# A change to a kernel

A Trainium2 kernel in raw Bass. Each change is traced through the code before it is run; then its result is given, and at the end why.

## The inputs

The reference program's inputs, by name, type and shape:

~~~text
L0_attn_x: float32 [4, 512, 128]
L0_attn_norm_w: float32 [128]
L0_attn_Wq: float32 [128, 128]
L0_attn_Wk: float32 [128, 128]
L0_attn_Wv: float32 [128, 128]
L0_attn_Wbeta: float32 [8, 128]
L0_attn_bbeta: float32 [8]
L0_attn_Wig: float32 [8, 128]
L0_attn_big: float32 [8]
L0_attn_Wog: float32 [8, 128]
L0_attn_bog: float32 [8]
L0_attn_Wout: float32 [128, 128]
L0_attn_bout: float32 [128]
L0_ffn_weight: float32 [128, 128]
L0_ffn_aux_weight1: float32 [128, 128]
L0_ffn_aux_weight2: float32 [128, 128]
L0_ffn_bias: float32 [128]
L1_attn_weight: float32 [2048, 128]
L1_ffn_router_w: float32 [128, 8]
L1_ffn_router_b: float32 [8]
L1_ffn_w1: float32 [8, 128, 512]
L1_ffn_b1: float32 [8, 512]
L1_ffn_w2: float32 [8, 512, 128]
L1_ffn_b2: float32 [8, 128]
L1_ffn_game_emb: float32 [8, 128]
L2_attn_w_qkv: float32 [128, 384]
L2_attn_wo: float32 [128, 128]
L2_attn_lambda_q1: float32 [8]
L2_attn_lambda_q2: float32 [8]
L2_attn_lambda_k1: float32 [8]
L2_attn_lambda_k2: float32 [8]
L2_attn_norm_w: float32 [16, 8]
L2_ffn_router_w: float32 [8, 128]
L2_ffn_w1: float32 [8, 128, 512]
L2_ffn_w2: float32 [8, 512, 128]
L3_attn_Wq: float32 [128, 128]
L3_attn_Wk: float32 [128, 128]
L3_attn_Wv: float32 [128, 128]
L3_attn_norm_w: float32 [8, 16]
L3_attn_Wo: float32 [128, 128]
L3_attn_bo: float32 [128]
L3_attn_diff_weight: float32 []
L3_ffn_gate_w: float32 [128, 8]
L3_ffn_w1: float32 [8, 128, 64]
L3_ffn_w2: float32 [8, 64, 128]
L3_ffn_w3: float32 [8, 128, 64]
~~~

## The kernel

This version passes the check below. Parts that the changes do not touch are left out, as marked.

~~~python
from contextlib import ExitStack
import numpy as np
import concourse.bass as bass
from concourse import mybir
F32 = mybir.dt.float32
BF16 = mybir.dt.bfloat16
ALU = mybir.AluOpType
ACT = mybir.ActivationFunctionType
AX = mybir.AxisListType.X
P = 128
B, L, C = 4, 512, 128
NT = B * L // P
TB = L // P
# ... lines 14 to 24 left out
        self.sem = ctx.enter_context(nc.semaphore(name))
# ... lines 26 to 33 left out
class Chain:
    def __init__(self, eng, signal, base=0):
        self.eng, self.counted, self.base, self.n = eng, signal, base, 0
    def link(self, ins):
        self.n += 1
        ins.then_inc(self.counted.sem, 1)
        self.eng.wait_ge(self.counted.sem, self.counted.at(self.base + self.n))
PARTS = [(0, 0), (0, 1), (1, 0), (0, 2), (2, 0), (1, 1)]
def split_masks(width, dims):
    slots = P // width
# ... lines 44 to 54 left out
def stack_weights(wq, wk, width, dims):
    slots = P // width
# ... lines 57 to 99 left out
class Kernel:
    def __init__(self, nc, ctx, a, out):
# ... lines 102 to 106 left out
        self.nT = sb("nT", [P, NT * P])
# ... lines 108 to 112 left out
        self.psum = ctx.enter_context(nc.psum_tensor("psum", [P, 8, 512], F32))
        self.banks = [self.psum[:, i, :] for i in range(8)]
# ... lines 115 to 147 left out
    def normalise(self, rms=False, sync=None):
        nc, X, N, nT, rs, mv = self.nc, self.X, self.N, self.nT, self.rs, self.mv
# ... lines 150 to 154 left out
        with nc.Block() as block:
# ... lines 156 to 158 left out
            def _(dve):
# ... lines 160 to 166 left out
                dve.tensor_scalar(rs[:, 0, :], mv[:, :, 1], LN_EPS, None, ALU.add).then_inc(variance.sem, 1)
                dve.wait_ge(root.sem, root.at(1))
                ch.link(dve.reciprocal(rs[:, 2, :], rs[:, 1, :]))
                if rms:
                    ch.link(dve.tensor_tensor(rs[:, 3, :], mv[:, :, 1], rs[:, 2, :], ALU.mult))
                    ch.link(dve.tensor_tensor(rs[:, 3, :], rs[:, 3, :], rs[:, 2, :], ALU.mult))
                    dve.tensor_scalar(rs[:, 0, :], rs[:, 3, :], 1e-6, None, ALU.add).then_inc(variance.sem, 1)
# ... lines 174 to 176 left out
                for t in range(NT):
                    ins = dve.tensor_scalar(N[:, t, :], X[:, t, :], mv[:, t, 0:1], rs[:, 2, t:t + 1],
                                            ALU.subtract, ALU.mult)
                    if t % TB == TB - 1:
                        ins.then_inc(rows.sem, 1)
# ... lines 182 to 201 left out
    def ffn0(self):
        nc, a = self.nc, self.a
        wload = self.semaphore_of("ffn0_weights")
        first = wload.start == 0
# ... lines 206 to 220 left out
        w, banks, X, y = self.f0w, self.banks, self.X, self.f0y
        with nc.Block() as block:
# ... lines 223 to 237 left out
            def _(dve):
# ... lines 239 to 243 left out
                for b in range(B):
                    dve.wait_ge(lin.sem, lin.at(b + 1))
                    dve.tensor_tensor(y[:, b * TB:(b + 1) * TB, :], banks[b][:].rearrange("p (t c) -> p t c", t=TB),
                                      self.f0bias[:].unsqueeze(1).broadcast_to([P, TB, P]),
                                      ALU.add).then_inc(biased.sem, 1)
# ... lines 249 to 263 left out
    def gla(self):
        nc, a, X, nT, banks, psum = self.nc, self.a, self.X, self.nT, self.banks, self.psum
# ... lines 266 to 315 left out
        def load(sp):
            for dst, name in arrays:
                sp.dma_start(dst[:], a[name]).then_inc(loaded.sem, 16)
# ... lines 319 to 323 left out
        S = {n: self.semaphore_of(f"gla_{n}") for n in names + loop_names}
# ... lines 325 to 382 left out
        with nc.Block() as block:
            @block.gpsimd
            def _(pool):
                def early(c, b):
                    p = b % 2
                    pool.wait_ge(S["proj"].sem, S["proj"].at(c * B + max(b - 1, 0)))
                    pool.tensor_copy(HS[:, p, :], nT[:, bass.ds(c * P + b * L, P)]).then_inc(S["tile"].sem, 1)
# ... lines 390 to 474 left out
            def _(dve):
                def early(c, b):
# ... lines 477 to 492 left out
                    dve.tensor_tensor(QK[:, p, :], T1[:], T2[:], ALU.add).then_inc(S["rot"].sem, 1)
                with dve.Fori(0, TB) as c:
                    ch = Chain(dve, S["ystep"], c * 2 * B)
                    early(c, 0)
                    for b in range(B):
# ... lines 498 to 515 left out
                        dve.scalar_tensor_tensor(out=M[:, b, :], in0=M[:, b, :],
                                                 scalar=MD[:, bass.ds(c + b * TB, 1)], in1=UM[:],
                                                 op0=ALU.mult, op1=ALU.add).then_inc(S["state"].sem, 1)
                        dve.wait_ge(S["outp"].sem, S["outp"].at(n + 1))
                        xt = tile(X, c, b).rearrange("p o c -> p (o c)")
                        dve.tensor_tensor(xt, banks[7][:, 0:C], xt, ALU.add).then_inc(S["x"].sem, 1)
        stage.close()
    def route(self, kind, weights, bias, counted):
        nc, nT, rt, cw = self.nc, self.nT, self.rt, self.cw
# ... lines 525 to 532 left out
        with nc.Block() as block:
# ... lines 534 to 550 left out
            def _(dve):
# ... lines 552 to 566 left out
                else:
# ... lines 568 to 574 left out
                    ch.link(dve.scalar_tensor_tensor(out=v, in0=first, scalar=-4.0, in1=e, op0=ALU.mult, op1=ALU.add))
                    best_of(v, rt[:, 5])
                    ch.link(dve.tensor_tensor(first, first, rt[:, 5], ALU.add))
                    if kind == 3:
                        dve.tensor_tensor(cw[:], first, e, ALU.mult)
                    else:
                        ch.link(dve.tensor_tensor(first, first, e, ALU.mult))
                        ch.link(dve.tensor_reduce(best[:, :, 3], first, AX, ALU.add))
                        ch.link(dve.tensor_scalar(best[:, :, 4], best[:, :, 3], 1e-9, 2.0, ALU.add, ALU.mult))
                        ch.link(dve.reciprocal(best[:, :, 5], best[:, :, 4]))
# ... lines 585 to 591 left out
    def moe(self, kind):
        nc, a, X, nT, cw, banks = self.nc, self.a, self.X, self.nT, self.cw, self.banks
        rload = self.semaphore_of("moe_small")
        if rload.start == 0:
            self.mw1 = self.sb("mw1", [P, 2, HI])
            self.mw2 = self.sb("mw2", [P, 2, IT, P])
            self.mh = self.sb("mh", [P, 2, IT, L])
# ... lines 599 to 606 left out
        def load_small(sp):
            for dst, name in ((self.router[1], "router1"), (self.router[2], "router2"), (self.rbias, "rbias"),
                              (self.b1, "b1"), (self.b2, "b2"), (self.game, "game")):
                sp.dma_start(dst[:], a[name]).then_inc(rload.sem, 16)
# ... lines 611 to 615 left out
        S = {n: self.semaphore_of(f"moe_{n}") for n in names}
# ... lines 617 to 624 left out
        with nc.Block() as block:
# ... lines 626 to 639 left out
            def _(pe):
                def up(i, p, u):
                    n = (i * 2 + p) * U + u
                    for it in range(IT):
                        if u:
                            pe.wait_ge(S["gelu"].sem, n * IT + S["gelu"].at(it + 1 - IT))
                        pe.matmul(banks[it], self.mw1[:, p, it * P:(it + 1) * P], nT[:, u * L:(u + 1) * L],
# ... lines 647 to 692 left out
            def _(dve):
                with dve.Fori(0, E // 2) as i:
                    ch = Chain(dve, S["step"], i * 2 * U)
                    for p in range(2):
                        e = i * 2 + p
                        if one:
                            dve.wait_ge(S["gamed"].sem, e + S["gamed"].at(1))
                            dve.scalar_tensor_tensor(
                                out=self.b1e[:, p, :], in0=banks[6][:, 0:IT], scalar=0.1,
                                in1=self.b1[:, bass.ds(e, 1), :].rearrange("p e n -> p (e n)"),
                                op0=ALU.mult, op1=ALU.add).then_inc(S["bias"].sem, 1)
                        for u in range(U):
# ... lines 705 to 707 left out
                            if one:
                                ch.link(dve.tensor_tensor(self.my[:, u % 2], y,
                                                          self.b2[:, bass.ds(e, 1), :].broadcast_to([P, TB, P]),
                                                          ALU.add))
                                y = self.my[:, u % 2]
                            for j in range(TB):
                                t = u * TB + j
                                last = dve.scalar_tensor_tensor(
                                    out=X[:, t, :], in0=y[:, j, :], scalar=cw[:, t, bass.ds(e, 1)], in1=X[:, t, :],
                                    op0=ALU.mult, op1=ALU.add)
# ... lines 718 to 728 left out
    def ffn3(self):
        nc, a, X, nT, cw, banks = self.nc, self.a, self.X, self.nT, self.cw, self.banks
# ... lines 731 to 750 left out
        S = {n: self.semaphore_of(f"f3_{n}") for n in names}
# ... lines 752 to 754 left out
        def scores(t):
            return cw[:, bass.ds(t, 1), :].rearrange("p o e -> p (o e)").unsqueeze(2).broadcast_to([P, E, H3])
        def v(ap):
            return ap.rearrange("p (e n) -> p e n", e=E)
        with nc.Block() as block:
            @block.gpsimd
            def _(pool):
                with pool.Fori(0, M) as i:
                    for p in range(2):
                        pool.wait_ge(S["proj"].sem, i * 2 + S["proj"].at(0))
                        pool.tensor_copy(n_[:, p, :], nT[:, bass.ds((i * 2 + p) * P, P)]).then_inc(S["tile"].sem, 1)
# ... lines 766 to 796 left out
            def _(dve):
                with dve.Fori(0, M) as i:
                    ch = Chain(dve, S["step"], i * 2)
                    for p in range(2):
                        t = i * 2 + p
                        dve.wait_ge(S["proj"].sem, t + S["proj"].at(1))
                        for s in range(2):
                            last = dve.tensor_tensor(v(z[:, p, s, :]), v(banks[s]), scores(t), ALU.mult)
                        last.then_inc(S["z"].sem, 1)
                        dve.wait_ge(S["tanh"].sem, t + S["tanh"].at(1))
                        ch.link(dve.scalar_tensor_tensor(out=th[:, p, :], in0=th[:, p, :], scalar=1.0, in1=z[:, p, 0, :],
                                                         op0=ALU.add, op1=ALU.mult))
# ... lines 809 to 812 left out
                        dve.tensor_tensor(xt, banks[4][:, 0:P], xt, ALU.add).then_inc(S["x"].sem, 1)
        for x in S.values():
            x.passed(NT)
    def attention(self, kind):
        nc, a, X, N, nT, psum, banks = self.nc, self.a, self.X, self.N, self.nT, self.psum, self.banks
        width, dims = {1: (64, 8), 2: (32, 4), 3: (64, 8)}[kind]
        slots = P // width
        T = slots * TB
        GROUPS = 8
        GC = C // GROUPS
        heads_g = {1: 2, 2: 2, 3: 1}[kind]
        DV = C // (GROUPS * heads_g)
        peaks = kind != 1
# ... lines 826 to 829 left out
        masks = sb("masks", [P, 4 + 2 * slots])
        wst = sb("wst", [P, 2 * P])
        HIGH = sb("HIGH", [P, 2, L], BF16)
        REST = sb("REST", [P, 2, L])
        LOW = sb("LOW", [P, 2, L], BF16)
        KS = sb("KS", [P, L], BF16)
        QS = sb("QS", [P, B, L], BF16)
        KM = sb("KM", [P, B, slots, L], BF16)
        EX = sb("EX", [P, 2, slots, TB, L])
        aload = self.semaphore_of("at_load")
        aux = [(WS[:].rearrange("p g n -> p (g n)"), f"ws{kind}"), (masks[:], f"masks{kind}")]
        if kind == 1:
            WL = sb("WL", [P, NH1 * P])
            aux.append((WL[:], "wl1"))
            OT = sb("OT", [P, 2, L])
            SUMS = sb("SUMS", [P, 2, slots, TB])
            INV = sb("INV", [P, 2, slots, TB])
        else:
            V = sb("V", [P, NT, C])
            ON = sb("ON", [P, NT, C])
            VST = sb("VST", [P, 2, TB, 2, 32])
            OT = sb("OT", [P, L])
            QM = sb("QM", [P, 2, L], BF16)
            MAXI = sb("MAXI", [P, 2, TB, slots])
            NM = sb("NM", [P, TB, P], BF16)
            INV = sb("INV", [P, TB, slots])
            TMP = sb("TMP", [P, TB * slots, DV])
# ... lines 857 to 859 left out
            MIX = sb("MIX", [P, 4])
# ... lines 861 to 867 left out
            else:
                BO = sb("BO", [P, C])
                SEL = sb("SEL", [P, 2 * 32])
                aux += [(BO[:], "bo"), (SEL[:], "sel3"), (MIX[:, 0:1], "dw")]
        names = ("proj high rest low stack masked peak reduced negated placed shifted score exp value taken "
                 "gathered joined weights vstage step pstep vproj vready fixed").split()
        S = {n: self.semaphore_of(f"at_{n}") for n in names}
        def load(sp):
            for dst, name in aux:
                sp.dma_start(dst, a[name]).then_inc(aload.sem, 16)
# ... lines 878 to 880 left out
        if kind != 1:
            with nc.Block() as block:
                @block.tensor
                def _(pe):
                    for b in range(B):
                        for j in range(TB):
                            t = b * TB + j
                            last = pe.matmul(banks[b][:, j * P:(j + 1) * P], nT[:, t * P:(t + 1) * P], WV[:],
# ... lines 889 to 899 left out
                def _(dve):
# ... lines 901 to 903 left out
                    if kind == 2:
                        ch.link(dve.tensor_tensor(LSC[:], LAM[:, 0:2], LAM[:, 2:4], ALU.mult))
                        dve.tensor_reduce(LD[:], LSC[:], AX, ALU.add).then_inc(S["fixed"].sem, 1)
                        dve.wait_ge(S["vready"].sem, S["vready"].at(1))
                        ch.link(dve.tensor_tensor(MIX[:, 2:3], LD[:, 1:2], LD[:, 0:1], ALU.subtract))
                        ch.link(dve.tensor_scalar(MIX[:, 0:1], MIX[:, 2:3], -0.8, None, ALU.add))
                    else:
                        ch.link(dve.tensor_scalar(MIX[:, 1:2], MIX[:, 0:1], -1.0, 1.0, ALU.mult, ALU.add))
                        ch.link(dve.tensor_scalar(MIX[:, 0:1], MIX[:, 0:1], -1.0, None, ALU.mult))
                    ch.link(dve.memset(VST[:, :, :, :, DV:DV + 1], 1.0))
# ... lines 914 to 918 left out
        class Item:
            def __init__(self, G, b, off, first, last):
                self.real = not (first and b + off < 0) and not (last and b + off >= B)
# ... lines 922 to 924 left out
                self.first4 = first and b + off < B
            def count(self, name, per, done):
                v = self.G * (B * per) + (self.b * per + done + S[name].start)
                return v
        def drive(eng, step, before=None):
            if before:
                before()
            for b in range(B):
                step(0, b, True, False)
            with eng.Fori(1, GROUPS - 1) as G:
                for b in range(B):
                    step(G, b, False, False)
            for b in range(B):
# ... lines 938 to 944 stand in the diff
        with nc.Block() as block:
            @block.gpsimd
            def _(pool):
                def weights(it):
                    if not it.first:
                        pool.wait_ge(S["proj"].sem, it.count("proj", 2, 0))
                    pool.tensor_copy(wst[:], WS[:, bass.ds(it.G, 1), :].rearrange("p g n -> p (g n)")
                                     ).then_inc(S["weights"].sem, 1)
                def parts(it):
                    for s in range(2):
                        pool.wait_ge(S["rest"].sem, it.count("rest", 2, s + 1))
                        pool.tensor_tensor(LOW[:, s, :], REST[:, s, :],
                                           masks[:, 2 * s + 1:2 * s + 2].broadcast_to([P, L]), ALU.mult
                                           ).then_inc(S["low"].sem, 1)
                        pool.wait_ge(S["low"].sem, it.count("low", 2, s + 1))
                        if s == 1 and not it.first:
                            pool.wait_ge(S["masked"].sem, it.count("masked", 1, 0))
                        dst = QS[:, it.b, :] if s == 0 else KS[:]
                        pool.tensor_tensor(dst, REST[:, s, :], LOW[:, s, :], ALU.subtract).then_inc(S["stack"].sem, 1)
                def values(it):
                    if not (it.first or (it.first_b1)):
                        pool.wait_ge(S["value"].sem, it.count("value", 1, -1))
                    src = V[:, it.b * TB:(it.b + 1) * TB, bass.ds(it.G * GC, GC)]
                    pool.tensor_copy(VST[:, it.p, :, 0:heads_g, 0:DV],
                                     src.rearrange("p t (h d) -> p t h d", h=heads_g)).then_inc(S["vstage"].sem, 1)
                def start():
                    weights(Item(0, 0, 0, True, False))
                    for b in range(3):
                        parts(Item(0, b, 0, True, False))
                def step(G, b, first, last):
                    new = Item(G, b, 3, first, last)
# ... lines 976 to 979 left out
                    if new.real:
                        if new.b == 0:
                            weights(new)
                        if peaks and not new.first4:
                            pool.wait_ge(S["shifted"].sem, new.count("shifted", 1, -3))
                        if not peaks and not new.first4:
                            pool.wait_ge(S["score"].sem, new.count("score", T, -3 * T))
                        parts(new)
                drive(pool, step, start)
            @block.tensor
            def _(pe):
                def project(it, s, shifted=None):
                    if s == 0 and it.b == 0:
                        pe.wait_ge(S["weights"].sem, it.G + S["weights"].at(1))
                    if s == 1 or not it.first:
                        pe.wait_ge(S["rest"].sem, it.count("rest", 2, s))
                    if peaks and shifted and shifted.real:
                        pe.wait_ge(S["shifted"].sem, shifted.count("shifted", 1, 1))
                    pe.matmul(banks[0], wst[:, s * P:(s + 1) * P], nT[:, it.b * L:(it.b + 1) * L],
                              start=True, stop=True).then_inc(S["proj"].sem, 1)
                def peak(it, i):
                    j, qt = divmod(i, TB)
                    if i == 0:
                        pe.wait_ge(S["masked"].sem, it.count("masked", 1, 1))
                    tile, before = last_user(i, 3)
                    if not (before and it.first):
                        pe.wait_ge(S["reduced"].sem, it.count("reduced", T, tile + 1 - (T if before else 0)))
                    pe.matmul(banks[PEAK_BANKS[i % 3]], QS[:, it.b, qt * P:(qt + 1) * P], KM[:, it.b, j, :],
                              start=True, stop=True).then_inc(S["peak"].sem, 1)
                def place(it, new, done):
                    pe.wait_ge(S["negated"].sem, it.count("negated", 1, 1))
                    if new.real:
                        pe.wait_ge(S["rest"].sem, new.count("rest", 2, done))
                    if not it.first:
                        pe.wait_ge(S["shifted"].sem, it.count("shifted", 1, 0))
                    for qt in range(TB):
                        last = pe.matmul(banks[0][:, qt * P:(qt + 1) * P], NM[:, qt, :], self.identb[:],
                                         start=True, stop=True)
                    last.then_inc(S["placed"].sem, 1)
                def score(it, i):
                    j, kt = divmod(i, TB)
                    if i == 0:
                        ready = "shifted" if peaks else "masked"
                        pe.wait_ge(S[ready].sem, it.count(ready, 1, 1))
                    tile, before = last_user(i, 3)
                    if not (before and it.first):
                        pe.wait_ge(S["exp"].sem, it.count("exp", T, tile + 1 - (T if before else 0)))
                    q = qmat[:, it.p, :] if peaks else QS[:, it.b, :]
                    pe.matmul(banks[SCORE_BANKS[i % 3]], KM[:, it.b, j, kt * P:(kt + 1) * P], q,
                              start=True, stop=True).then_inc(S["score"].sem, 1)
                def value(it, c):
                    if c == 0:
                        pe.wait_ge(S["exp"].sem, it.count("exp", T, T))
                    if kind == 1:
# ... lines 1034 to 1036 left out
                        ins = pe.matmul(banks[VALUE_BANKS[j]], N[:, it.b * TB + kt, :], EX[:, it.p, j, kt, :],
                                        start=(kt == 0), stop=(kt == TB - 1))
                        if kt == TB - 1:
                            ins.then_inc(S["value"].sem, 1)
                        return
                    if c == 0:
                        pe.wait_ge(S["vstage"].sem, it.count("vstage", 1, 1))
                        if not it.first:
                            pe.wait_ge(S["joined"].sem, it.count("joined", 1, 0))
                    if kind == 2:
                        for j in range(slots):
                            ins = pe.matmul(banks[2][32 * j:32 * j + 32, :], VST[:, it.p, c, j // 2, :],
                                            EX[:, it.p, j, c, :], start=(c == 0), stop=(c == TB - 1))
                    elif c % 2 == 1:
                        for kt in (c - 1, c):
                            for j in range(slots):
                                at = 32 * (j + 2 * (kt % 2))
                                ins = pe.matmul(banks[2][at:at + 32, :], VST[:, it.p, kt, 0, :],
                                                EX[:, it.p, j, kt, :], start=(kt < 2), stop=(kt >= 2))
                    if c == TB - 1:
                        ins.then_inc(S["value"].sem, 1)
                def gather(it, j=0):
                    if kind == 1:
                        pe.wait_ge(S["taken"].sem, it.count("taken", 2, j + 1))
                        if not it.first:
                            pe.wait_ge(S["joined"].sem, it.count("joined", 2, j - 1))
                        for qt in range(TB):
                            ins = pe.matmul(banks[1 + j][:, qt * P:(qt + 1) * P], OT[:, j, qt * P:(qt + 1) * P],
                                            WL[:, bass.ds((it.G * 2 + j) * P, P)], start=True, stop=True)
                    else:
                        pe.wait_ge(S["taken"].sem, it.count("taken", 1, 1))
                        n = SEL.shape[1]
                        for qt in range(TB):
                            ins = pe.matmul(banks[2][:, qt * n:(qt + 1) * n], OT[:, qt * P:(qt + 1) * P],
                                            SEL[:], start=True, stop=True)
                    ins.then_inc(S["gathered"].sem, 1)
                def start():
# ... lines 1074 to 1076 left out
                            project(it, s)
                    if peaks:
                        for it in begin[:2]:
                            for i in range(T):
                                peak(it, i)
                            if it.first:
                                place(it, begin[2], 2)
                def step(G, b, first, last):
                    old, now, mid, nxt, new = (Item(G, b, o, first, last) for o in (-1, 0, 1, 2, 3))
                    for i in range(T):
                        if new.real and i == AT_Q:
                            project(new, 0, now)
                        if new.real and i == AT_K:
                            project(new, 1, mid)
                        score(now, i)
                        if peaks and nxt.real:
                            peak(nxt, i)
                        if peaks and mid.real and i == AT_PLACE:
                            place(mid, new, 1)
                        if old.real:
                            if kind == 1:
                                value(old, i)
                                if i == T - 2:
                                    gather(old, 0)
                                if i == T - 1:
                                    gather(old, 1)
                            else:
                                if i in AT_VALUE:
                                    value(old, AT_VALUE.index(i))
                                if i == AT_GATHER[0]:
                                    gather(old)
                drive(pe, step, start)
                end = Item(GROUPS - 1, B - 1, 0, False, True)
                for c in range(T if kind == 1 else TB):
                    value(end, c)
                for j in range(2 if kind == 1 else 1):
                    gather(end, j)
            @block.scalar
            def _(act):
                act.preload_act_table(ACT.Exp)
                def high(it, s):
                    act.wait_ge(S["proj"].sem, it.count("proj", 2, s + 1))
                    act.activation(HIGH[:, s, :], banks[0], ACT.Copy).then_inc(S["high"].sem, 1)
                def exp(it, i):
# ... lines 1121 to 1125 left out
                    act.wait_ge(S["score"].sem, it.count("score", T, i + 1))
# ... lines 1127 to 1129 left out
                def take(it):
                    act.wait_ge(S["value"].sem, it.count("value", 1, 1))
                    if not it.first:
                        act.wait_ge(S["gathered"].sem, it.count("gathered", 1, 0))
                    act.activation(OT[:], banks[2], ACT.Copy).then_inc(S["taken"].sem, 1)
                def start():
                    for b in range(3):
                        for s in range(2):
                            high(Item(0, b, 0, True, False), s)
                def step(G, b, first, last):
                    old, now, new = (Item(G, b, o, first, last) for o in (-1, 0, 3))
                    now.second = first and b == 1
                    for i in range(T):
                        exp(now, i)
                        if new.real and i in (AT_Q, AT_K):
                            high(new, int(i == AT_K))
                        if kind != 1 and old.real and i == AT_TAKE:
                            take(old)
                drive(act, step, start)
                if kind != 1:
                    take(Item(GROUPS - 1, B - 1, 0, False, True))
            @block.vector
            def _(dve):
                st, st2 = S["step"], S["pstep"]
                def rest(it, s):
                    dve.wait_ge(S["high"].sem, it.count("high", 2, s + 1))
                    if not it.first:
# ... lines 1157 to 1170 stand in the diff
                    dve.tensor_reduce(MAXI[:, it.p, qt, j:j + 1], banks[PEAK_BANKS[i % 3]], AX, ALU.max
                                      ).then_inc(S["reduced"].sem, 1)
                def negate(it):
                    dve.wait_ge(S["reduced"].sem, it.count("reduced", T, T))
                    if not it.first:
                        dve.wait_ge(S["placed"].sem, it.count("placed", 1, 0))
                    nm = NM[:].rearrange("p t (s w) -> p t s w", s=slots)
                    hi, mid = nm[:, :, :, 6 * dims], nm[:, :, :, 6 * dims + 1]
                    dve.tensor_scalar(hi, MAXI[:, it.p], -1.0, None, ALU.mult).then_inc(st.sem, 1)
                    dve.wait_ge(st.sem, it.count("step", 1, 1))
                    dve.scalar_tensor_tensor(out=mid, in0=MAXI[:, it.p], scalar=-1.0, in1=hi, op0=ALU.mult,
                                             op1=ALU.subtract).then_inc(S["negated"].sem, 1)
                def shift(it):
                    dve.wait_ge(S["placed"].sem, it.count("placed", 1, 1))
                    dve.tensor_tensor(QM[:, it.p, :], banks[0], QS[:, it.b, :], ALU.add).then_inc(S["shifted"].sem, 1)
                def take(it, j):
                    dve.wait_ge(S["value"].sem, it.count("value", 2, j + 1))
                    if not it.first:
                        dve.wait_ge(S["gathered"].sem, it.count("gathered", 2, j - 1))
                    dve.tensor_copy(OT[:, j, :], banks[VALUE_BANKS[j]]).then_inc(S["taken"].sem, 1)
                def invert(it):
                    dve.wait_ge(S["exp"].sem, it.count("exp", T, T))
                    dve.reciprocal(INV[:, it.p], SUMS[:, it.p]).then_inc(S["fixed"].sem, 1)
                def join1(it, j):
                    dve.wait_ge(S["gathered"].sem, it.count("gathered", 2, j + 1))
                    dve.wait_ge(S["fixed"].sem, it.count("fixed", 1, 1))
                    if j == 1:
                        dve.wait_ge(S["joined"].sem, it.count("joined", 2, 1))
                    for qt in range(TB):
                        t = it.b * TB + qt
                        ins = dve.scalar_tensor_tensor(out=X[:, t, :], in0=banks[1 + j][:, qt * P:(qt + 1) * P],
# ... lines 1202 to 1224 stand in the diff
                        for s in range(2):
                            rest(it, s)
                        mask(it)
                    if peaks:
# ... lines 1229 to 1242 stand in the diff
                            rest(new, int(i == AT_K + 1))
                        if kind == 1 and old.real:
                            if i == TB:
                                take(old, 0)
                    if kind == 1:
                        if old.real:
                            take(old, 1)
                            join1(old, 0)
                            join1(old, 1)
                        invert(now)
# ... lines 1253 to 1264 stand in the diff
                    for j in range(2):
                        take(end, j)
# ... lines 1267 to 1273 stand in the diff
        S["masked"].passed(items)
        S["weights"].passed(GROUPS)
        S["score"].passed(T * items)
        S["exp"].passed(T * items)
        two = 2 if kind == 1 else 1
        for n in ("value", "taken", "gathered", "joined"):
            S[n].passed(two * items)
        if kind == 1:
            S["fixed"].passed(items)
        else:
            for n in ("peak", "reduced"):
                S[n].passed(T * items)
            for n in ("negated", "placed", "shifted", "vstage", "step"):
                S[n].passed(items)
            S["pstep"].passed(3 * items)
            self.attention_out(kind, S, ON, NW, WO, MIX, BO if kind == 3 else None, EX)
# ... lines 1290 to 1292 left out
    def attention_out(self, kind, S, ON, NW, WO, MIX, BO, EX):
        nc, X, banks = self.nc, self.X, self.banks
        step, sqrt_in, sqrt_out = S["step"], S["negated"], S["placed"]
        ready, proj, turned, taken = S["shifted"], S["gathered"], S["value"], S["taken"]
# ... lines 1297 to 1299 left out
        G = 16 if kind == 2 else 1
# ... lines 1301 to 1303 left out
        with nc.Block() as block:
            @block.vector
            def _(dve):
# ... lines 1307 to 1310 left out
                ch.link(dve.tensor_reduce(RM[:, 0, :], SQ.rearrange("p t (g w) -> p (t g) w", g=G), AX, ALU.add))
                dve.tensor_scalar(RM[:, 1, :], RM[:, 0, :], 1.0 / W, eps, ALU.mult, ALU.add).then_inc(sqrt_in.sem, 1)
                dve.wait_ge(sqrt_out.sem, sqrt_out.at(1))
                ch.link(dve.reciprocal(RM[:, 1, :], RM[:, 2, :]))
                ch.link(dve.tensor_tensor(grouped, grouped, RM[:, 1, :].unsqueeze(2).broadcast_to([P, NT * G, W]),
                                          ALU.mult))
                if kind == 2:
                    for b in range(B):
                        for t in range(TB):
                            ins = dve.scalar_tensor_tensor(
                                out=ONT[:, b * L:(b + 1) * L].rearrange("p (d h t) -> p t h d", d=8, t=TB)[:, t],
                                in0=ON[:, b * TB + t, :].rearrange("p (h d) -> p h d", d=8), scalar=0.2,
                                in1=NW[:].rearrange("p (h d) -> p h d", d=8), op0=ALU.mult, op1=ALU.mult)
                        ins.then_inc(ready.sem, 1)
                else:
                    for b in range(B):
                        s = slice(b * TB, (b + 1) * TB)
                        dve.tensor_tensor(ON[:, s, :], ON[:, s, :], NW[:].unsqueeze(1).broadcast_to([P, TB, C]),
                                          ALU.mult).then_inc(ready.sem, 1)
                for b in range(B):
# ... lines 1331 to 1333 left out
                    if kind == 3:
                        ch.link(dve.tensor_tensor(SQ[:, s, :], y, BO[:].unsqueeze(1).broadcast_to([P, TB, C]), ALU.add))
                        dve.scalar_tensor_tensor(out=X[:, s, :], in0=SQ[:, s, :], scalar=MIX[:, 1:2], in1=X[:, s, :],
                                                 op0=ALU.mult, op1=ALU.add)
                    else:
                        dve.tensor_tensor(X[:, s, :], y, X[:, s, :], ALU.add)
            @block.scalar
            def _(act):
                act.wait_ge(sqrt_in.sem, sqrt_in.at(1))
                act.activation(RM[:, 2, :], RM[:, 1, :], ACT.Sqrt).then_inc(sqrt_out.sem, 1)
                if kind == 3:
                    for b in range(B):
                        act.wait_ge(turned.sem, turned.at(b + 1))
                        act.activation(ONT[:, b * L:(b + 1) * L], banks[b], ACT.Copy).then_inc(taken.sem, 1)
            @block.tensor
            def _(pe):
# ... lines 1350 to 1355 left out
                for b in range(B):
                    src = taken if kind == 3 else ready
                    pe.wait_ge(src.sem, src.at(b + 1))
                    for j in range(TB):
                        last = pe.matmul(banks[4 + b][:, j * P:(j + 1) * P], ONT[:, b * L + j * P:b * L + (j + 1) * P],
# ... lines 1361 to 1372 left out
def everywhere(v):
    return np.ascontiguousarray(np.broadcast_to(np.asarray(v).reshape(1, -1), (P, np.asarray(v).size)))
def layout(i):
# ... lines 1376 to 1378 left out
    a["f0w"] = np.stack([i["L0_ffn_weight"].T, i["L0_ffn_aux_weight1"], i["L0_ffn_aux_weight2"]], axis=1)
    a["f0bias"] = everywhere(i["L0_ffn_bias"])
    a["router1"] = i["L1_ffn_router_w"]
    a["router2"] = i["L2_ffn_router_w"].T
# ... lines 1383 to 1385 left out
    a["game"] = i["L1_ffn_game_emb"].T
    for n in (1, 2):
        a[f"w1_{n}"] = i[f"L{n}_ffn_w1"]
        a[f"w2_{n}"] = i[f"L{n}_ffn_w2"].reshape(E, IT, P, C).transpose(0, 2, 1, 3).reshape(E, P, IT * C)
    w1, w3 = (i[f"L3_ffn_{w}"].transpose(1, 0, 2).reshape(C, E * H3) for w in ("w1", "w3"))
    a["f3w"] = np.stack([w1, w3], axis=1)
# ... lines 1392 to 1398 left out
    a["ws3"] = stack_weights(i["L3_attn_Wq"].T, i["L3_attn_Wk"].T, 64, 8).reshape(C, -1)
    a["wv2"], a["wv3"] = qkv[:, 2 * C:], i["L3_attn_Wv"].T
    a["wo2"], a["wo3"] = i["L2_attn_wo"], i["L3_attn_Wo"].T
# ... lines 1402 to 1405 left out
    a["gla_w"] = np.concatenate([i[f"L0_attn_{n}"] for n in ("Wq", "Wk", "Wv", "Wbeta", "Wig", "Wog")]).T
    a["gla_nw"] = i["L0_attn_norm_w"].reshape(C, 1)
    a["gla_gb"] = everywhere(np.concatenate([i[f"L0_attn_{n}"] for n in ("bbeta", "big", "bog")]))
    a["gla_wo"], a["gla_bo"] = i["L0_attn_Wout"].T, everywhere(i["L0_attn_bout"])
    return {k: np.ascontiguousarray(v) for k, v in a.items()}
def kernel(**inputs):
# ... lines 1412 to 1420 left out
    return np.ascontiguousarray(r.results[0]["out_0_dram"].transpose(1, 0, 2)).reshape(B, L, C)
~~~

## The check

Each version is built for the chip and then run in the instruction-level simulator with its race detector on. The run must end, and the outputs must be finite and agree with the reference within bounds. A version can fail by a data race, a semaphore race, a deadlock, NaN or inf, wrong values, a read of memory that it has not written, or a refusal by the build. The simulator fills memory that was never written with NaN and refuses most reads of bytes that still belong to an earlier tile. The race detector takes semaphore waits and drains, with what follows from them, as order. Queue order serves between TensorE's matmuls and transposes, except in the row-tile case below; on another engine it does not order a compute instruction's write after an earlier compute instruction's read, whatever the distance. It also counts as data races, when nothing orders them, two engines on one PSUM bank and 32-partition quadrant, reads included; two matmuls from different row tiles of one tiling mode into one bank and quadrant; and two Pool instructions in which different Q7 cores both read or both write the same 16 partitions, the cores being counted from each operand's start partition. A wait on an engine's compute instruction covers its earlier compute instructions. Most reads of SBUF or PSUM bytes last written under another tensor's name are refused, padding included.

## Change 1, to the kernel above

~~~diff
--- before.py
+++ after.py
@@ -938,7 +938,7 @@
                 step(GROUPS - 1, b, False, True)
         SCORE_BANKS, PEAK_BANKS, VALUE_BANKS = (5, 6, 7), (1, 3, 4), (3, 4)
         AT_Q, AT_PLACE, AT_K, AT_VALUE, AT_TAKE, AT_GATHER = (
-            (2, 5, 8, (1, 4, 7, 10), 12, (13, 14, 15)) if kind == 2 else (0, 2, 4, (0, 1, 3, 5), 6, (7,)))
+            (1, 5, 8, (2, 4, 6, 9), 10, (12,)) if kind == 2 else (0, 2, 3, (0, 1, 3, 4), 4, (5,)))
         def last_user(i, ring):
             return (i - ring, False) if i >= ring else (max(k for k in range(T) if k % ring == i % ring), True)
         qmat = QM if peaks else None
@@ -1157,14 +1157,16 @@
                         dve.wait_ge(S["stack"].sem, it.count("stack", 2, s - 1))
                     dve.scalar_tensor_tensor(out=REST[:, s, :], in0=HIGH[:, s, :], scalar=masks[:, 2 * s:2 * s + 1],
                                              in1=banks[0], op0=ALU.mult, op1=ALU.add).then_inc(S["rest"].sem, 1)
-                def mask(it):
-                    dve.wait_ge(S["stack"].sem, it.count("stack", 2, 2))
-                    if not it.first4:
-                        dve.wait_ge(S["score"].sem, it.count("score", T, -3 * T))
-                    for j in range(slots):
+                def mask(it, part=range(slots)):
+                    if part[0] == 0:
+                        dve.wait_ge(S["stack"].sem, it.count("stack", 2, 2))
+                        if not it.first4:
+                            dve.wait_ge(S["score"].sem, it.count("score", T, -3 * T))
+                    for j in part:
                         ins = dve.tensor_scalar(KM[:, it.b, j, :], KS[:], masks[:, 4 + j:5 + j],
                                                 masks[:, 4 + slots + j:5 + slots + j], ALU.mult, ALU.add)
-                    ins.then_inc(S["masked"].sem, 1)
+                    if part[-1] == slots - 1:
+                        ins.then_inc(S["masked"].sem, 1)
                 def reduce(it, i):
                     j, qt = divmod(i, TB)
                     dve.wait_ge(S["peak"].sem, it.count("peak", T, i + 1))
@@ -1202,23 +1204,29 @@
                                                        scalar=INV[:, it.p, j, qt:qt + 1], in1=X[:, t, :],
                                                        op0=ALU.mult, op1=ALU.add)
                     ins.then_inc(S["joined"].sem, 1)
-                def join(it, base):
+                def join(it, part=range(4)):
                     n = SEL.shape[1] // slots if kind == 2 else 32
                     O = banks[2][:, 0:TB * slots * n].rearrange("p (t s w) -> p t s w", t=TB, s=slots)
-                    dve.wait_ge(S["gathered"].sem, it.count("gathered", 1, 1))
-                    dve.reciprocal(INV[:], O[:, :, :, DV]).then_inc(st2.sem, 1)
-                    dve.wait_ge(st2.sem, base(1))
                     odd = INV[:].rearrange("p t (h i) -> p t h i", i=2)[:, :, :, 1]
-                    dve.tensor_scalar(odd, odd, MIX[:, 0:1], None, ALU.mult).then_inc(st2.sem, 1)
-                    dve.wait_ge(st2.sem, base(2))
-                    dve.tensor_tensor(TMP[:], O.rearrange("p t s w -> p (t s) w")[:, :, 0:DV],
-                                      INV[:].rearrange("p t s -> p (t s)").unsqueeze(2).broadcast_to([P, TB * slots, DV]),
-                                      ALU.mult).then_inc(st2.sem, 1)
-                    dve.wait_ge(st2.sem, base(3))
                     both = TMP[:].rearrange("p (t h i) d -> p t h i d", t=TB, i=2)
                     out = ON[:, it.b * TB:(it.b + 1) * TB, bass.ds(it.G * GC, GC)]
-                    dve.tensor_tensor(out.rearrange("p t (h d) -> p t h d", h=heads_g), both[:, :, :, 0, :],
-                                      both[:, :, :, 1, :], ALU.add).then_inc(S["joined"].sem, 1)
+                    if 0 in part:
+                        dve.wait_ge(S["gathered"].sem, it.count("gathered", 1, 1))
+                        if not it.first:
+                            dve.wait_ge(S["joined"].sem, it.count("joined", 1, 0))
+                        dve.reciprocal(INV[:], O[:, :, :, DV]).then_inc(st2.sem, 1)
+                    if 1 in part:
+                        dve.wait_ge(st2.sem, it.count("pstep", 3, 1))
+                        dve.tensor_scalar(odd, odd, MIX[:, 0:1], None, ALU.mult).then_inc(st2.sem, 1)
+                    if 2 in part:
+                        dve.wait_ge(st2.sem, it.count("pstep", 3, 2))
+                        dve.tensor_tensor(TMP[:], O.rearrange("p t s w -> p (t s) w")[:, :, 0:DV],
+                                          INV[:].rearrange("p t s -> p (t s)").unsqueeze(2)
+                                          .broadcast_to([P, TB * slots, DV]), ALU.mult).then_inc(st2.sem, 1)
+                    if 3 in part:
+                        dve.wait_ge(st2.sem, it.count("pstep", 3, 3))
+                        dve.tensor_tensor(out.rearrange("p t (h d) -> p t h d", h=heads_g), both[:, :, :, 0, :],
+                                          both[:, :, :, 1, :], ALU.add).then_inc(S["joined"].sem, 1)
                 def start():
                     begin = [Item(0, b, 0, True, False) for b in range(3)]
                     for it in begin:
@@ -1229,14 +1237,20 @@
                         for it in begin[:2]:
                             for i in range(T):
                                 reduce(it, i)
-                            negate(it)
                             if it.first:
+                                negate(it)
                                 shift(it)
                 def step(G, b, first, last):
                     old, now, mid, nxt, new = (Item(G, b, o, first, last) for o in (-1, 0, 1, 2, 3))
                     for i in range(T):
                         if peaks and nxt.real:
                             reduce(nxt, i)
+                        if peaks and mid.real and i == 0:
+                            negate(mid)
+                        if peaks and i >= T - slots and new.real:
+                            mask(new, [i - (T - slots)])
+                        if peaks and i >= T - 2 and old.real:
+                            join(old, [0] if i == T - 2 else [1])
                         if peaks and mid.real and i == AT_PLACE + 1:
                             shift(mid)
                         if new.real and i in (AT_Q + 1, AT_K + 1):
@@ -1253,12 +1267,8 @@
                         if new.real:
                             mask(new)
                         return
-                    if nxt.real:
-                        negate(nxt)
-                    if new.real:
-                        mask(new)
                     if old.real:
-                        join(old, lambda k: old.count("pstep", 3, k))
+                        join(old, [2, 3])
                 drive(dve, step, start)
                 end = Item(GROUPS - 1, B - 1, 0, False, True)
                 if kind == 1:
@@ -1267,7 +1277,7 @@
                     for j in range(2):
                         join1(end, j)
                 else:
-                    join(end, lambda k: end.count("pstep", 3, k))
+                    join(end)
         items = GROUPS * B
         for n in ("proj", "high", "rest", "low", "stack"):
             S[n].passed(2 * items)
~~~

### Trace

1. Hunks in order.
- Hunk 1: the AT_ slots. Kind 2: AT_Q 1, AT_PLACE 5, AT_K 8, AT_VALUE (2,4,6,9), AT_TAKE 10, AT_GATHER (12,). Other kinds: 0, 2, 3, (0,1,3,4), 4, (5,). These order work on PSUM banks 0 and 2 across TensorE, ScalarE and VectorE.
- Hunk 2: `mask` takes a list of slots; KM, KS, waits on `stack` and `score`, increment of `masked`.
- Hunk 3: `join` is split in four; INV, TMP, ON, bank 2, `pstep`, `joined`, with a new wait on `joined`.
- Hunk 4: `negate` moves from the step that reduces an item to i == 0 of the next step; masks and joins move into the i loop.
- Hunk 5: the end of the step keeps only `join(old, [2, 3])`.
- Hunk 6: the final join calls all parts.

2. Sizes. `{1: (64, 8), 2: (32, 4), 3: (64, 8)}` gives slots 2, 4, 2, and T = slots * TB = 8, 16, 8. `peaks = kind != 1`, so kinds 2 and 3 run peak, negate, place and shift. AT_GATHER[0] exists in both tuples, and AT_VALUE has four entries for c = 0..3.

3. Kind 1. PE at i=0 projects s=0; ScalarE takes `high` at i=0; VectorE does `rest(new, 0)` at i=1. PE at i=3 projects s=1, waiting for `rest` 1, which VectorE reaches without any peak work. ScalarE's `high(new, 1)` follows exp(now, 3), which needs score(now, 3), issued just after that projection. VectorE does `rest(new, 1)` at i=4, then `take(old, 0)`. Each wait points to earlier work, so kind 1 moves on. Its mask call has the default part, so both `if`s fire as before.

4. Does the split mask lose order in kind 2? Calls come at i = 12, 13, 14, 15 with part [0]..[3]. The first waits for both `stack` counts and for `it.count("score", T, -3 * T)`; for new = 4 that is 4T - 3T = T scores, so item 0, the earlier user of KM[:, 0], is done. The last increments `masked`, and a wait on it covers the three before. Pool overwrites KS only after `S["masked"]`. The split keeps the order.

5. Is NM or MAXI reused too soon by the later negate? In step 0, mid = item 1, reduced in `start` and not negated there, because `negate(it)` now sits under `if it.first`. It waits for `reduced` 2T and for `placed` 1, which `place(begin[0])` gives. At i=0, `reduce(nxt, 0)` writes MAXI of item 2's parity, while negate reads item 1's. The next write to item 1's parity is item 3's reduction in the next step. It waits on a peak that PE issues after `place(mid)` waited on `negated`, so negate's reads are ordered ahead of it.

6. Does the split join race on INV or TMP? Part 0 waits for `gathered` and for every earlier `joined`, so the previous item's TMP and INV reads have finished before the reciprocal. Parts 1, 2 and 3 wait on `pstep` 3·index + 1, 2, 3, with increments in that order. Bank 2 is rewritten by `value` only after `S["joined"]` of the item before. The new wait in part 0 closes the INV reuse.

7. Bank 0 in kind 2. PE: project s=0 at 1, place at 5, project s=1 at 8. VectorE: rest 0 at 2, shift at 6, rest 1 at 9. `place` waits for `rest` done=1; VectorE reaches rest 0 after reductions 0..2, whose peaks PE issues by i=2. Project s=1 at i=8 waits for `shifted` of mid. VectorE reaches shift after reductions 0..6, and peaks 0..6 were issued by i=6, before that wait. The gather at i=12 waits for `taken`, which ScalarE does at i=10 after exp(now, 10), and value's last matmul is at i=9. VectorE's join at i=14 needs that gather and peaks up to 14, which PE can issue. Kind 2 advances.

8. Bank 0 in kind 3, same question with AT_PLACE = 2, AT_K = 3. Step 0 is G=0, b=0: mid = item 1, nxt = item 2, new = item 3. The start code shifts item 0 only (`if it.first:`), so `shifted` stands at start+1; `start` issues 16 peaks.
- PE i=0: project(new, 0, now) waits for `shifted` 1, present; score, peak(item 2, 0): `peak` 17.
- PE i=1: peak 18.
- PE i=2: peak 19, then place(mid, new, 1), which waits for `negated` of item 1 (VectorE i=0) and `rest(new, 0)` (VectorE i=1). Both come.
- PE i=3: `if new.real and i == AT_K: project(new, 1, mid)` runs first, before `score(now, i)` and `peak(nxt, i)`. It executes `pe.wait_ge(S["shifted"].sem, shifted.count("shifted", 1, 1))`, which for item 1 is start+2.

9. Who gives `shifted` 2? Only `shift(mid)`, on VectorE, at `i == AT_PLACE + 1`, so i=3. In that trip the first statement is `if peaks and nxt.real: reduce(nxt, i)`. reduce(item 2, 3) waits for `it.count("peak", T, i + 1)` = 16 + 4 = 20. PE has issued 19, and the 20th comes after the projection in trip 3, which is itself waiting. So PE waits for VectorE's shift, and VectorE waits for PE's peak. Both streams run in their own order, and nothing else increments either semaphore.

10. Could an omitted line break the ring? The printed `place`, `project`, `reduce` head, `shift` and step bodies hold all four links. The item flags left out (lines 922-924) matter for `first`. Item 1 likely does not count as first; step 1 likewise has mid = item 2, whose shift comes only in its i=3. In the removed tuple AT_K was 4, so peak 3 had been issued before PE's wait; the new 3 loses that one trip.

11. Weighing. Kinds 1 and 2 show no race or lost wait in the changed lines. The ring in kind 3 is certain on every schedule, since it depends on queue order and semaphore counts alone. No operand, shape or buffer size changed illegally. The forecast is that the layer-3 attention stops in its first step, TensorE on `shifted` and VectorE on `peak`.

Verdict before the run: it deadlocks (chance of passing: 3 in 100).

### Result

The version deadlocked.

~~~text
DeadlockException: Deadlock detected!
simulate(): machine quiescent with 45 timeline(s) still parked — deadlock:
  core 0 I-11749: parked on SemWait { wait: SyncWait { sync_type: semaphore, id: 159, ant_name: Some("at_rest"), wait_mode: sem_ge_imm, wait_value: Some(136), wait_reg: None }, receive_overhead_ns: 35 }
  core 0 I-12021: parked on SemWait { wait: SyncWait { sync_type: semaphore, id: 167, ant_name: Some("at_shifted"), wait_mode: sem_ge_imm, wait_value: Some(38), wait_reg: None }, receive_overhead_ns: 29 }
  core 0 I-12934: parked on SemWait { wait: SyncWait { sync_type: semaphore, id: 168, ant_name: Some("at_score"), wait_mode: sem_ge_imm, wait_value: Some(772), wait_reg: None }, receive_overhead_ns: 8 }
[cut]
~~~

## Trying a fix

Steps 8 and 9 found it. TensorE is parked on at_shifted 38, likely item 1; at_score 772 is ScalarE's exp(now, 3), at_rest 136 Pool's parts of item 3. The message is cut before VectorE's line. AT_K must exceed AT_PLACE + 1, so 4.

~~~diff
--- before.py
+++ after.py
@@ -939,5 +939,5 @@
         SCORE_BANKS, PEAK_BANKS, VALUE_BANKS = (5, 6, 7), (1, 3, 4), (3, 4)
         AT_Q, AT_PLACE, AT_K, AT_VALUE, AT_TAKE, AT_GATHER = (
-            (1, 5, 8, (2, 4, 6, 9), 10, (12,)) if kind == 2 else (0, 2, 3, (0, 1, 3, 4), 4, (5,)))
+            (1, 5, 8, (2, 4, 6, 9), 10, (12,)) if kind == 2 else (0, 2, 4, (0, 1, 3, 4), 4, (5,)))
         def last_user(i, ring):
             return (i - ring, False) if i >= ring else (max(k for k in range(T) if k % ring == i % ring), True)
~~~

With AT_K at 4, TensorE issues peak(nxt, 3) before it waits on `shifted`, so reduce 3 and then shift can run. ScalarE takes high before take at i=4, VectorE does rest at 5, and the masks at 6 and 7 find `stack` reachable. No count changes, and kind 1 gets back its former projection slot. The earlier take and gather in kind 3 have not yet run, but each waits only for work already issued. Chance of passing: 91 in 100.

The patched version passed the check.

The pass confirms that the ring is gone and that layer 3's earlier take and gather run clean with the moved negation, masks and joins; no hunk was tested alone, and the patched version was not run on a chip. It cures the fault. It gives up one tuple value of the change: kinds 1 and 3 project `s=1` a slot later. `AT_PLACE` 1 in that tuple, or projecting after the peak within a trip, are other places to mend; neither was run.

## Why change 1 failed

The deciding rule comes from the code: two in-order streams, each waiting for something that the other issues later. Before the change, the second projection stood one trip behind the shift, so the peak that VectorE had to reduce first was already issued. The Trainium skill's TensorE page says matmuls start and complete in program order, and that VectorE is strict FIFO. A chip would therefore hang too (not run).

The trace in hindsight. Steps 8 and 9 decided it. One false phrase, in step 9: "nothing else increments either semaphore". `attention_out` binds `ready` to `S["shifted"]` and increments it four times; layer 2's four came earlier and are in the start value (32 items and 4, so 36, which makes 38 the count for item 1), and layer 3's come only after this block, so the ring stands. Step 6 credits the new wait on `joined` with too much: `value` already waits for `joined` of the item before, and `gather` follows it on TensorE, so the wait on `gathered` already ordered the reuse of INV. Step 10 hedged on the left-out item flags; the wait for 38 shows that item 1 was not shifted in `start`, which settles it. The failing run got through kinds 1 and 2, as steps 3 and 7 held, and the patched version passed the whole check, so the rest of the change holds no race that the check reports.

To carry over. When a slot constant moves a waiting instruction earlier in one engine's unrolled loop, list for that trip what each engine issues before and after its wait. Check that the awaited increment does not sit behind something the waiting engine has yet to issue, for every kind that uses the tuple.
